# A change to a kernel

A Trainium2 kernel in raw Bass. Each change is traced through the code before it is run; then its result is given, and at the end why.

## The inputs

From the reference program:

~~~python
kernel_name = 'mk_vit_tower_cls_d1_tok_img256_r4_f965d7'
~~~

The reference program's inputs, by name, type and shape:

~~~text
x: float32 [32, 64, 64, 3]
cls_tok: float32 [1, 1, 64]
L0_tok_fc0_w: float32 [3, 32]
L0_tok_fc0_b: float32 [32]
L0_tok_sw0: float32 [32, 32, 20, 20]
L0_tok_cw0: float32 [32, 32]
L0_tok_cb0: float32 [32]
L0_tok_sw1: float32 [32, 32, 20, 20]
L0_tok_cw1: float32 [32, 32]
L0_tok_cb1: float32 [32]
L0_tok_sw2: float32 [32, 32, 20, 20]
L0_tok_cw2: float32 [32, 32]
L0_tok_cb2: float32 [32]
L0_tok_sw3: float32 [32, 32, 20, 20]
L0_tok_cw3: float32 [32, 32]
L0_tok_cb3: float32 [32]
L0_tok_fc1_w: float32 [32, 64]
L0_tok_fc1_b: float32 [64]
L0_tok_fc2_w: float32 [64, 1]
L0_tok_fc2_b: float32 [1]
L0_attn_w_qkv: float32 [64, 192]
L0_attn_b_qkv: float32 [192]
L0_attn_w_proj: float32 [64, 64]
L0_attn_b_proj: float32 [64]
L0_ffn_gate_w: float32 [64, 64]
L0_ffn_lattice_weights: float32 [64, 64, 64]
L0_ffn_out_w: float32 [64, 64]
L0_ffn_out_b: float32 [64]
L0_ffn_ln_g: float32 [64]
L0_ffn_ln_b: float32 [64]
~~~

## The kernel

This version passes the check below. Parts that the changes do not touch are left out, as marked.

~~~python
from contextlib import ExitStack
import concourse.bass as bass
from concourse import mybir
NIMG, GRID, CH, MODES, LAYERS = 32, 64, 32, 20, 4
FC = 64
RI = 2
B4 = 4
NG = 4
GIMG = B4 * NG
PASSES = NIMG // GIMG
PIX = GRID * GRID
BANK = 512
KYG = MODES // B4
KXD = MODES // B4
MIXB = KYG * KXD
KOUT = RI * MODES
Q = 32
OCT = 8
NOCT = GIMG // OCT
ROUNDS = GIMG // 2
SPW = KYG * KOUT
N_MIX = (MIXB + 3) // 4
SETS = 2
RING = 5
SLOT = [0, 1, 2, 3, 4]
LAST = MODES - B4
SPARE = 3
# ... lines 28 to 33 stand in the diff
    return max(k, 1)
def pixels_done(k):
    return max(PIXEL_ORDER.index(i) for i in range(k + 1)) + 1
FB = 4
EXPAND_AT = 4
BIAS = CH
DH0 = CH + 1
EH0 = DH0 + KOUT
TABLE = EH0 + 4 * Q
ROWN = 64
TOK = GRID + 1
HEADS, HD = 8, 8
# ... lines 46 to 50 left out
BC = 4
# ... lines 52 to 55 left out
VH = HD + 1
LW = EXPERTS + 2
SENTINEL = -3.0e38
LB = 8
LK = NIMG // LB
PAIRS = EXPERTS // 2
OUTPUT_AT = [84, 104, 136]
PROJECT_AT = [n + 2 * i for n in OUTPUT_AT for i in range(LB // BC)]
ADD_AT = [n + 2 for n in PROJECT_AT]
CENTRE_AT = [n + 6 for n in OUTPUT_AT]
# ... lines 66 to 75 stand in the diff
def logits_slot(b):
    return (b + LB) % NIMG
def part_banks(c):
    return 2 * c if c < 2 else 6
# ... lines 80 to 88 left out
    def __init__(self, sem, per_turn, unit=1, credit=0):
        self.sem, self.stride, self.unit, self.credit = sem, per_turn * unit, unit, credit
class Steps:
    def __init__(self, eng):
        self.eng, self.turn = eng, 0
    def wait(self, count, done):
        value = self.turn * count.stride + done * count.unit + count.credit
        if value > 0:
            self.eng.wait_ge(count.sem, value)
    def next(self):
        self.turn += 1
def vit_kernel(nc, coords_w, coords_c, expand0, fc0_t, tables, spec_w, fc1_w, fc1_b, fc2_w, fc2_b,
# ... lines 101 to 104 left out
    with ctx:
        def sb(name, shape, dt=F32):
            return ctx.enter_context(nc.sbuf_tensor(name, shape, dt))
        def sem(name):
            return ctx.enter_context(nc.semaphore(name))
        X = sb("X", [128, NG, B4, 4, 4, GRID])
# ... lines 111 to 115 left out
        S0 = sb("S0", [128, NOCT * SPW])
# ... lines 117 to 125 left out
        ZC = work[:, 0:2048].rearrange("p (s y c v) -> p s y c v", s=NOCT, c=CH, v=2)
# ... lines 127 to 129 left out
        FH = work[:, 4096:8192].rearrange("p (r n) -> p r n", n=BANK)
        HO = work[:, 8192:10240].rearrange("p (a b) -> p a b", a=4)
        DW = sb("DW", [128, 2, 2 * Q])
        EW = sb("EW", [128, 2 * GRID])
        ident = sb("ident", [128, 128])
        TABLES = sb("TABLES", [128, LAYERS, TABLE])
        E0 = sb("E0", [128, OCT, 128])
        F0 = sb("F0", [CH, OCT, Q])
        W0 = sb("W0", [128, OCT, CH])
        W1 = sb("W1", [128, FC])
        B1 = sb("B1", [128, 1])
        W2 = sb("W2", [128, CH])
        B2 = sb("B2", [128, 1])
# ... lines 143 to 152 left out
        PSALL = ctx.enter_context(nc.psum_tensor("PSALL", [128, 8, BANK], F32))
        PS = [PSALL[:, i, :] for i in range(8)]
        spec_bank, mix_bank = PS[2:4], PS[6:8]
        first_consts, consts = sem("columns_dft_loaded"), sem("consts_loaded")
        psum_zeroed, ring_zeroed = sem("psum_zeroed"), sem("weights_ring_zeroed")
        NF = GIMG * FB // 2
        xp_ready, c_full = Count(sem("pixels_on_partitions"), GIMG), Count(sem("columns_full"), columns_done(GIMG - 1))
        half_full = Count(sem("first_half_columns_full"), GIMG - 2)
        z_ready = Count(sem("rows_on_partitions"), GIMG)
        sp_full, sp_ready = Count(sem("sp_full"), ROUNDS), Count(sem("sp_ready"), ROUNDS)
# ... lines 163 to 171 left out
        c0_full, z0_ready = Count(sem("coords_columns_full"), 1), Count(sem("coords_rows_on_partitions"), NOCT)
        s0_full, s0_ready = Count(sem("coords_spectrum_full"), 1), Count(sem("coords_spectrum_ready"), 1)
        w0_full, w0_ready = Count(sem("fc0_pointwise_full"), 1), Count(sem("fc0_pointwise_ready"), 1)
        xw_in, xc_in = Count(sem("coords_pixels_loaded"), 1, unit=16), Count(sem("coords_loaded"), 1, unit=16)
        fc1_full, fc1_ready = Count(sem("fc1_full"), NF), Count(sem("fc1_ready"), NF)
        fc2_full, fc2_ready = Count(sem("fc2_full"), GIMG), Count(sem("fc2_ready"), GIMG)
# ... lines 178 to 215 left out
        st = sb("st", [TOK, 4, NIMG])
# ... lines 217 to 225 left out
        var_ready, dev_ready = sem("variance_ready"), sem("deviation_ready")
        centred, squared, y_ready = sem("centred"), sem("squared"), sem("layernorm_ready")
        hb_ready, hl_ready, ob_ready = sem("residual_and_bias_ready"), sem("residual_and_shift_ready"), sem("output_bias_ready")
        sum_ready, mean_ready, square_sum_ready = sem("sums_ready"), sem("means_ready"), sem("square_sums_ready")
        inverse_ready, half_ready = sem("inverse_deviations_ready"), sem("first_half_normalized")
# ... lines 231 to 252 left out
        def straight(eng, d, x, count):
            at = 64 * x + RI * B4 * d
# ... lines 255 to 257 left out
        def tail_sync(sp):
            sp.dma_start(H[1:TOK, NIMG - B4:], hidden_tokens[:, NIMG - B4:]).then_inc(last_h_in, 16)
# ... lines 260 to 267 left out
            sp.wait_ge(out_stored, 16 * LK)
        def tail_tensor(pe):
# ... lines 270 to 299 left out
            for c in range(NC + 2):
                if c < NC:
                    pe.wait_ge(y_ready, c * BC // LB + 1)
# ... lines 303 to 336 left out
            def values(b):
# ... lines 338 to 340 left out
                for h in range(HEADS):
                    at, v = (b % BC * HEADS + h) * VH, (b * HEADS + h) * VH
# ... lines 343 to 356 left out
            def gate_rows(c):
                if c < 4:
                    pe.wait_ge(pj_ready, (ROWS_AT - 5) // BC + c)
# ... lines 360 to 364 left out
                if c % 2 == 0:
                    pe.wait_ge(y_ready, LK + c * BC // LB + 1)
# ... lines 367 to 376 left out
            def score_rows(c):
                if c < 2:
                    pe.wait_ge(s_ready, NIMG - 1 + c)
                elif c == 2:
                    pe.wait_ge(lg_ready, 6)
                elif c == 4:
# ... lines 383 to 386 left out
                for i in range(BC):
                    b = c * BC + i
                    for g in range(2):
                        m = pe.transpose(PS[part_banks(c) + g][0:3 * EH, i * TOK:(i + 1) * TOK],
                                         SC3[b // LB % 2][:, b % LB, g].rearrange("p t e -> p (t e)"), ident[0:TOK, 0:TOK])
                m.then_inc(st_full, 1)
            for i in range(TAIL_STEPS):
# ... lines 394 to 401 left out
                if LAG + 1 < i < NIMG + LAG + 2 and (i - LAG - 2) % BC == BC - 1:
                    if i > ROWS_AT:
                        pe.wait_ge(lg_ready, min((i - ROWS_AT) // BC + 1, 4))
                    turn_attended((i - LAG - 2) // BC)
                if rows_step(i - 1) is not None:
                    gate_logits(rows_step(i - 1))
                if rows_step(i) is not None:
                    gate_rows(rows_step(i))
# ... lines 410 to 417 stand in the diff
            def broadcast(n):
                z, ep = n // PAIRS, n % PAIRS
                if ep == 0:
# ... lines 421 to 423 left out
                for i in range(2):
                    m = pe.matmul(PS[n % 4][64 * i:64 * i + 64, 0:ZT], SEL[:, ep % (EH // 2), 64 * i:64 * i + 64],
                                  PARTS3[:, 2 * ep // EH, z * ZT:(z + 1) * ZT],
                                  start=True, stop=True, skip_group_check=True, tile_position=(0, 64 * i))
                if n % 2:
                    m.then_inc(bc_full, 1)
            def expert_products(n):
# ... lines 431 to 434 left out
                for i in range(2):
                    m = pe.matmul(PS[4 + z % 2][64 * i:64 * i + GRID, 0:ZT], WE[:, ep + i, :], ZX[:, (n + i) % ZR, :],
                                  start=(ep == 0), stop=(ep == PAIRS - 2), tile_position=(0, 64 * i), skip_group_check=True)
# ... lines 438 to 467 left out
        def tail_scalar(act):
            act.wait_ge(tail_w, 16 * TAIL_LOADS)
            def feature_rows(c, rows, done):
                act.wait_ge(yt_full, done + c + 1)
                nc.scalar.copy(YT[0:rows, c * CT:(c + 1) * CT], PS[c % 2][0:rows, 0:CT]).then_inc(yt_ready, 1)
            def deviation(n, k):
                a = slice(k * LB, (k + 1) * LB)
                act.wait_ge(var_ready, n * LK + k + 1)
                nc.scalar.activation(st[:, 2, a], st[:, 1, a], ACT.Sqrt).then_inc(dev_ready, 1)
# ... lines 477 to 500 left out
            def exp_logits(k):
                a = slice(k * LB, (k + 1) * LB)
                act.wait_ge(le_ready, k + 1)
                nc.scalar.activation(SC[:, a], SC[:, a], ACT.Exp).then_inc(lx_ready, 1)
            def gate_rows_out(c):
                act.wait_ge(gt_full, c + 1)
                nc.scalar.copy(YT[:, c * CT:(c + 1) * CT], (PS[7] if c < 4 else PS[6])[:, 0:CT]).then_inc(gt_ready, 1)
            def gate_logits_out(c):
# ... lines 509 to 511 left out
                at = logits_slot(c * BC)
                nc.scalar.copy(LG[:, at:at + BC, 0:EXPERTS],
                               PS[7][0:TOK, 0:BC * EXPERTS].rearrange("p (b e) -> p b e", b=BC)).then_inc(lg_ready, 1)
            def high_part(c):
                t = slice(c * CT, (c + 1) * CT)
                act.wait_ge(st_full, c + 1)
                nc.scalar.copy(PARTS3[0:3 * EH, :, t], PSALL[0:3 * EH, part_banks(c):part_banks(c) + 2, 0:CT]).then_inc(high_ready, 1)
            def middle_part(c):
                t = slice(c * CT, (c + 1) * CT)
                act.wait_ge(rest_ready, c + 1)
                nc.scalar.copy(PARTS3[0:2 * EH, :, t], REST[0:2 * EH, :, t]).then_inc(mid_ready, 1)
            for i in range(TAIL_STEPS):
# ... lines 524 to 528 left out
                if 1 <= i <= NIMG:
# ... lines 530 to 532 left out
                    if b % BC == BC - 1:
                        a = slice(b - BC + 1, b + 1)
                        nc.scalar.activation(emx[:, a], smx[:, a], ACT.Exp, scale=-1.0).then_inc(em_ready, 1)
                if i >= LAG and i - LAG < NIMG:
                    b = i - LAG
                    act.wait_ge(pt_full, b + 1)
                    if b >= 2:
                        act.wait_ge(o_full, b - 1)
# ... lines 541 to 548 stand in the diff
                    gate_rows_out(rows_step(i))
                if i == CHOICE_AT + 2:
                    exp_logits(0)
                if i == PARTS_AT:
                    high_part(0)
# ... lines 554 to 565 stand in the diff
                    middle_part(2 * k)
                    high_part(2 * k + 1)
                    middle_part(2 * k + 1)
                    if k + 1 < LK:
                        exp_logits(k + 1)
# ... lines 571 to 573 left out
                if z >= 2:
                    deviation(2, z - 2)
                act.wait_ge(zx_used, (z + 1) * PAIRS // 2)
                nc.scalar.copy(LT[:, z * ZT:(z + 1) * ZT], PS[4 + z % 2][:, 0:ZT]).then_inc(lt_ready, 1)
# ... lines 578 to 580 left out
            deviation(2, LK - 1)
        def outside_sums_out(act, c):
            act.wait_ge(nv_full, c + 1)
            nc.scalar.copy(NV[:, c * BC:(c + 1) * BC, :], PS[5 + c % 2][0:TOK, 0:BC * GRID].rearrange("p (b d) -> p b d", b=BC)
                           ).then_inc(nv_ready, 1)
        def turn_out(act, c):
            act.wait_ge(ot_full, c + 1)
            nc.scalar.copy(OT[:, c % 2, :], PS[7][0:GRID, 0:CT]).then_inc(ot_ready, 1)
        def shifted_logits(eng, k):
            a = slice(k * LB, (k + 1) * LB)
            at = logits_slot(k * LB)
            eng.tensor_tensor(SC[:, a], LG[:, at:at + LB, 0:EXPERTS], M8[:, a, 0:1].broadcast_to([TOK, LB, EXPERTS]), ALU.subtract
                              ).then_inc(le_ready, 1)
        def thrice_scores(eng, k, g):
            a, thrice = slice(k * LB, (k + 1) * LB), [TOK, LB, 3, EH]
            eng.tensor_tensor(SC3[k % 2][:, :, g], SC[:, a, g * EH:(g + 1) * EH].unsqueeze(2).broadcast_to(thrice),
                              st[:, 3, a].unsqueeze(2).unsqueeze(3).broadcast_to(thrice), ALU.mult).then_inc(sc_ready, 1)
        def low_part(ops, eng, c):
            t = slice(c * CT, (c + 1) * CT)
            eng.wait_ge(mid_ready, c + 1)
            ops.tensor_tensor(PARTS3[0:EH, :, t], REST[0:EH, :, t], PARTS3[0:EH, :, t], ALU.subtract).then_inc(lo_ready, 1)
        def tail_pool(pool):
            pool.wait_ge(tail_w, 16 * TAIL_LOADS)
            def square(n, k):
                a = slice(k * LB, (k + 1) * LB)
                pool.wait_ge(centred, n * LK + k + 1)
                nc.gpsimd.tensor_tensor(Y[:, a, 1, :] if n < 2 else SQ[:, a], TMP[:, a], TMP[:, a], ALU.mult).then_inc(squared, 1)
            pool.wait_ge(mix_full.sem, PASSES * LAYERS * mix_full.stride)
# ... lines 609 to 615 left out
            def residual_and_bias(k):
                a = slice(k * LB, (k + 1) * LB)
                nc.gpsimd.tensor_tensor(H[:, a], H[:, a], BP[:].unsqueeze(1).broadcast_to([TOK, LB, GRID]), ALU.add).then_inc(hb_ready, 1)
            def weigh_outside(c):
                a = slice(c * BC, (c + 1) * BC)
# ... lines 621 to 625 left out
            def chosen_scores(k):
                a = slice(k * LB, (k + 1) * LB)
# ... lines 628 to 632 left out
            for i in range(TAIL_STEPS):
# ... lines 634 to 638 left out
                if i < 3 * SELECTED:
                    r, e = EH * (i // SELECTED), i % SELECTED * 8
                    pool.wait_ge(sub_ready, i + 1)
                    nc.gpsimd.tensor_copy(SEL[r:r + EH].rearrange("p a n -> p (a n)").rearrange("p (e n) -> p e n", e=EH)[:, e:e + 8],
                                          ident[r:r + EH, r + e:r + e + 8].unsqueeze(2).broadcast_to([EH, 8, GRID])
# ... lines 644 to 646 left out
                    pool.wait_ge(sub_ready, i + 1)
                    nc.gpsimd.memset(SEL[3 * EH:128], 0.0).then_inc(sel_ready, 1)
                    pool.wait_ge(sel_ready, i + 1)
                if i < NIMG and i % LB == 5:
# ... lines 651 to 662 stand in the diff
                nc.gpsimd.tensor_tensor(F[:, a], Y[:, a, 0, :], OB[:].unsqueeze(1).broadcast_to([TOK, LB, GRID]), ALU.add
                                        ).then_inc(ob_ready, 1)
            def residual_and_shift(k):
                a = slice(k * LB, (k + 1) * LB)
                nc.gpsimd.tensor_tensor(H[:, a], H[:, a], LNB[:].unsqueeze(1).broadcast_to([TOK, LB, GRID]), ALU.add
                                        ).then_inc(hl_ready, 1)
            for k in range(1, LK):
# ... lines 670 to 682 left out
            output_bias(LK - 1)
            residual_and_shift(LK - 1)
            pool.wait_ge(hl_ready, LK)
            for k in range(LK):
                square(2, k)
                if k < LK - 1:
                    a = slice(k * LB, (k + 1) * LB)
# ... lines 690 to 693 left out
                    nc.gpsimd.tensor_tensor(TMP[:, a], TMP[:, a], H[:, a], ALU.add).then_inc(out_ready, 1)
        def tail_vector(dve):
# ... lines 696 to 704 left out
            def centre(src, k):
# ... lines 706 to 708 left out
                nc.vector.tensor_tensor(TMP[:, a], src[:, a], over(st[:, 0, a]), ALU.subtract).then_inc(centred, 1)
            def variances(squares, n, k):
                a = slice(k * LB, (k + 1) * LB)
                dve.wait_ge(squared, n * LK + k + 1)
                link(nc.vector.reduce_sum(st[:, 1, a], squares[:, a], AX.X))
                nc.vector.tensor_scalar(st[:, 1, a], st[:, 1, a], 1.0 / GRID, EPS, ALU.mult, ALU.add).then_inc(var_ready, 1)
            def deviations(n, k):
                a = slice(k * LB, (k + 1) * LB)
                dve.wait_ge(dev_ready, n * LK + k + 1)
                link(nc.vector.reciprocal(st[:, 3, a], st[:, 2, a]))
                return a
            def first_norm(k):
                a = deviations(0, k)
                nc.vector.tensor_tensor(Y[:, a, 0, :], TMP[:, a], over(st[:, 3, a]), ALU.mult).then_inc(y_ready, 1)
            def in_head(m):
                if m in (9, 10):
                    if m == 9:
                        dve.wait_ge(fc1_full.sem, fc1_full.stride + GIMG)
# ... lines 727 to 733 left out
            def tail():
# ... lines 735 to 739 left out
                for c in range(NC):
# ... lines 741 to 748 left out
                    nc.vector.tensor_tensor(V[:, c * BC:(c + 1) * BC, :, 0:HD],
                                            heads(PS[4][0:TOK, 0:BC * GRID].rearrange("p (b d) -> p b d", b=BC)),
                                            heads(rows(BV[:], BC)), ALU.add).then_inc(v_ready, 1)
# ... lines 752 to 762 left out
                def residual(c):
# ... lines 764 to 766 left out
                    nc.vector.tensor_tensor(H[:, a, :], PS[7][0:TOK, 0:BC * GRID].rearrange("p (b d) -> p b d", b=BC),
                                            H[:, a, :], ALU.add).then_inc(pj_ready, 1)
                def choice(k, step):
                    a = slice(k * LB, (k + 1) * LB)
                    if step == 0:
# ... lines 772 to 776 left out
                    if step == 1:
# ... lines 778 to 780 left out
                    if step in (2, 3):
                        for b in range(k * LB + (step - 2) * BC, k * LB + (step - 1) * BC):
                            m = nc.vector.match_replace(LR[:, b, :], M8[:, b, :], LG[:, logits_slot(b), :], -SENTINEL)
                        link(m)
                    if step == 4:
                        at = logits_slot(k * LB)
                        nc.vector.tensor_tensor(TMP[:, a], LR[:, a, 0:EXPERTS], LG[:, at:at + LB, 0:EXPERTS], ALU.not_equal).then_inc(chosen, 1)
                    if step == 6:
                        dve.wait_ge(weighed, k + 1)
                        link(nc.vector.reduce_sum(st[:, 0, a], SC[:, a], AX.X))
                        link(nc.vector.reciprocal(st[:, 3, a], st[:, 0, a]))
                        dve.sem_inc(weight_ready, 1)
                    if step in (7, 8) and k == 0:
                        thrice_scores(nc.vector, k, step - 7)
                def rest(c):
                    t = slice(c * CT, (c + 1) * CT)
                    dve.wait_ge(high_ready, c + 1)
                    nc.vector.tensor_tensor(REST[0:2 * EH, :, t], PSALL[0:2 * EH, part_banks(c):part_banks(c) + 2, 0:CT], PARTS3[0:2 * EH, :, t], ALU.subtract
                                            ).then_inc(rest_ready, 1)
                def second_norm(k, step):
                    a = slice(k * LB, (k + 1) * LB)
                    if step == 0:
                        dve.wait_ge(pj_ready, (k + 1) * LB // BC)
                        nc.vector.reduce_sum(st[:, 0, a], H[:, a], AX.X).then_inc(sum_ready, 1)
# ... lines 805 to 827 stand in the diff
                        if i >= 4:
                            dve.wait_ge(pt_full, i - 3)
                        nc.vector.tensor_tensor(
                            PR[:, i % 4].rearrange("p (a h) t -> p a (h t)", a=2), SPR[i % 2][0:TOK],
                            BAND4[:].unsqueeze(1).broadcast_to([TOK, 2, 4 * TOK]), ALU.mult).then_inc(s_ready, 1)
                        dve.wait_ge(s_ready, i + 1)
                        nc.vector.reduce_max(smx[:, i, :], PR[:, i % 4], AX.X).then_inc(max_ready, 1)
                    if LAG + 1 <= i <= NIMG + LAG and (i - LAG - 1) % BC == BC - 1:
# ... lines 836 to 843 stand in the diff
                    if i == NIMG + 1:
                        link(nc.vector.memset(LG[:, 0:LB, EXPERTS:LW], SENTINEL))
                    if CHOICE_AT <= i <= CHOICE_AT + 8:
                        choice(0, i - CHOICE_AT)
                    if i == PARTS_AT:
                        rest(0)
                        rest(1)
                    if i == PARTS_AT + 2:
                        low_part(nc.vector, dve, 1)
                def add_projection(c):
                    a = slice(c * BC, (c + 1) * BC)
# ... lines 855 to 857 left out
                    nc.vector.tensor_tensor(F[:, a, :], PS[6 + c % 2][0:TOK, 0:BC * GRID].rearrange("p (b d) -> p b d", b=BC),
                                            F[:, a, :], ALU.add).then_inc(f_ready, 1)
# ... lines 860 to 862 left out
                def finish_last(k):
                    variances(SQ, 2, k)
                    a = deviations(2, k)
                    nc.vector.tensor_tensor(TMP[:, a], TMP[:, a], over(st[:, 3, a]), ALU.mult).then_inc(ln_ready, 1)
                for n in range(0, NZ * PAIRS, 2):
# ... lines 868 to 870 left out
                    dve.wait_ge(bc_full, n // 2 + 1)
                    if n >= ZR:
                        dve.wait_ge(zx_used, (n - ZR) // 2 + 1)
# ... lines 874 to 881 stand in the diff
                            if step <= 8:
                                choice(k, step)
                            if step in (10, 12):
                                rest(2 * k + step // 12)
                    if n in ADD_AT:
                        add_projection(ADD_AT.index(n))
                    if n in CENTRE_AT:
                        centre_last(CENTRE_AT.index(n))
                    if n in FINISH_AT:
                        finish_last(FINISH_AT.index(n))
                for c in range(len(ADD_AT), NC):
                    add_projection(c)
                centre_last(LK - 1)
                finish_last(LK - 1)
                a = slice(NIMG - LB, NIMG)
                dve.wait_ge(ln_ready, LK)
                link(nc.vector.tensor_tensor(TMP[:, a], TMP[:, a], rows(LNG[:], LB), ALU.mult))
                nc.vector.tensor_tensor(TMP[:, a], TMP[:, a], H[:, a], ALU.add).then_inc(last_ready, 1)
# ... lines 900 to 902 left out
        def _(sp):
# ... lines 904 to 907 left out
            for dst, src in [(DW, dft_w), (TABLES, tables)]:
                sp.dma_start(dst[:], src).then_inc(first_consts, 16)
            for dst, src in [(E0, expand0), (F0, fc0_t), (EW, idft_w), (ident, ident_in),
                             (W1, fc1_w), (B1, fc1_b), (W2, fc2_w), (B2, fc2_b)]:
                sp.dma_start(dst[:], src).then_inc(consts, 16)
            sp.wait_ge(ring_zeroed, 1)
            turn, passes = Steps(sp), Steps(sp)
            def load_piece(kxd, layer):
                slot = SLOT[kxd]
                if slot in SLOT[:kxd]:
                    turn.wait(piece_used, SLOT.index(slot) + 1)
                else:
                    turn.wait(piece_used, -SLOT[::-1].index(slot))
# ... lines 921 to 949 left out
            for p in range(PASSES):
# ... lines 951 to 958 left out
                for n in range(NG):
                    if p == PASSES - 1 and n == 1:
                        sp.wait_ge(ho_out.sem, ho_out.stride)
                        sp.dma_start(H[0:1], cls_rows).then_inc(h_in, 16)
                        sp.dma_start(H[1:TOK, 0:GIMG], hidden_tokens[:, 0:GIMG]).then_inc(h_in, 16)
                    if p == PASSES - 1 and n == NG - 1:
                        sp.wait_ge(ho_out.sem, ho_out.stride + 128 * n)
                        sp.dma_start(H[1:TOK, GIMG:NIMG - B4], hidden_tokens[:, GIMG:NIMG - B4]).then_inc(middle_h_in, 16)
                    passes.wait(fc2_ready, B4 * (n + 1))
                    for d in range(4):
                        for q in range(2):
                            sp.dma_start(
                                hid_scr[p, n].rearrange("b (j q d n) -> q d j b n", j=2, q=2, d=4)[q, d],
                                HO[Q * d:Q * d + 2, :, 256 * q:256 * q + 256]).then_inc(ho_out.sem, 16)
                passes.next()
            sp.wait_ge(ho_out.sem, PASSES * NG * 128)
            tail_sync(sp)
        @block.tensor
        def _(pe):
# ... lines 978 to 982 left out
            turn, cols, passes, firsts = Steps(pe), Steps(pe), Steps(pe), Steps(pe)
# ... lines 984 to 995 left out
            def columns(s):
# ... lines 997 to 1004 left out
                for h in range(2):
                    for j in range(2):
                        for image, p in ((s, 0), (s, 2), (s - 1, 1), (s - 1, 3)):
                            if 2 <= image < GIMG:
                                m = pe.matmul(PS[pair_of(image) + p // 2][64 * j:64 * j + 64, p % 2 * 256:p % 2 * 256 + 256],
                                              DW[Q * p:Q * p + Q, h, :],
                                              XP[image][Q * p:Q * p + Q, h, 4 * j:4 * j + 4].rearrange("p u c v -> p c u v"),
                                              start=(h == 0), stop=(h == 1), skip_group_check=True, tile_position=(Q * p, 64 * j))
                                if image == s:
                                    first = m
                if s < GIMG:
# ... lines 1016 to 1018 left out
            def dft_rows(l, bank, at, z):
                for kyg in range(KYG):
                    for y in range(2):
                        m = pe.matmul(bank[64 * y:64 * y + 64, at + kyg * KOUT:at + kyg * KOUT + ROWN],
                                      z[:, 2 * kyg + y].rearrange("p c v -> p (c v)"), TABLES[:, l, DH0:DH0 + ROWN],
                                      start=True, stop=True, skip_group_check=True, tile_position=(0, 64 * y))
                return m
            def rows(l, k):
                r = k // 2
                cols.wait(z_ready, k + 1)
                if k % 2 == 0:
                    if r < 2:
                        turn.wait(x_ready, 0)
                    else:
                        turn.wait(sp_ready, r - 1)
                m = dft_rows(l, spec_bank[r % 2], k % 2 * SPW, Z[k % 4])
                if k % 2:
                    m.then_inc(sp_full.sem, 1)
            def forward(l):
                for s in range(2, GIMG + 1):
                    columns(s)
                    rows(l, s - 2)
                rows(l, GIMG - 1)
# ... lines 1042 to 1066 stand in the diff
                    firsts.next()
            def mix():
                for blk in range(MIXB):
                    kxd, kyg, job = blk // KYG, blk % KYG, blk // 4
                    if blk == 0:
                        turn.wait(sp_ready, ROUNDS)
# ... lines 1073 to 1076 left out
                    for q in range(B4):
                        c = (4 * kyg + q) * CH
                        m = pe.matmul(mix_bank[job % 2][32 * q:32 * q + RI * GIMG, (blk % 4) * 128:(blk % 4 + 1) * 128],
                                      SPEC[:, kyg, 4 * kxd + q, :], pieces[SLOT[kxd]][:, :, c:c + CH],
                                      start=True, stop=True, tile_position=(0, 32 * q))
                    if kyg == KYG - 1:
                        m.then_inc(piece_used.sem, 1)
                    if blk % 4 == 3 or blk == MIXB - 1:
                        if kyg == KYG - 1:
                            m = pe.matmul(mix_bank[job % 2][32 * q:32 * q + RI * GIMG, (blk % 4) * 128:(blk % 4 + 1) * 128],
                                          SPEC[:, kyg, 4 * kxd + q, :], pieces[SLOT[kxd]][:, :, c:c + CH],
                                          start=True, stop=True, tile_position=(0, 32 * q))
                        m.then_inc(mix_full.sem, 1)
            def inverse_rows(l, n, y):
# ... lines 1091 to 1094 left out
                elif y == 0:
# ... lines 1096 to 1106 left out
            def pointwise(l, n, t):
                for half in range(2):
                    if n or t:
                        turn.wait(x_ready, 2 * (2 * n + t) - 1 + half)
                    elif l == 0:
                        passes.wait(xc_in, 1)
                    for z in range(2):
                        p, bank = 2 * z + half, PS[2 * half + z]
# ... lines 1115 to 1151 left out
            def keep_busy(count):
                for i in range(count):
                    pe.matmul(PS[4], ident[:], work[:, 0:BANK], start=True, stop=True)
            def layer(p, l):
# ... lines 1156 to 1162 left out
                for n in range(NG):
                    for t in range(SETS):
                        if n == NG - 1 and t and l < LAYERS - 1:
                            two_columns()
                        if n == NG - 1 and t and l == LAYERS - 1 and p + 1 < PASSES:
                            first_columns_dft()
                        if n or t:
                            pointwise(l, n, t)
                        if n or t:
                            inverse_columns(n, t)
                        else:
# ... lines 1174 to 1185 stand in the diff
                for l in range(1, LAYERS):
                    layer(p, l)
# ... lines 1188 to 1222 stand in the diff
        @block.scalar
        def _(act):
            act.sem_inc(x_ready.sem, x_ready.credit)
            turn, passes, firsts = Steps(act), Steps(act), Steps(act)
            def spectrum(r, banks):
                turn.wait(sp_full, r + 1)
                nc.scalar.copy(
                    SPEC[:].rearrange("p k m (r y x n) -> p n x y (k m) r", r=RI, x=2, n=NG)[:, r // 2, r % 2],
                    banks[r % 2][:, 0:2 * SPW].rearrange("p (b n r) -> p b n r", b=2, r=RI)
                ).then_inc(sp_ready.sem, 1)
            def mixed(p, l):
                for j in range(N_MIX):
                    turn.wait(mix_full, j + 1)
                    w = min(BANK, MIXB * 128 - j * BANK)
                    nc.scalar.copy(MIXED[:, j * BANK:j * BANK + w].rearrange("p (n o v) -> p n v o", o=CH, v=2),
                                   mix_bank[j % 2][:, 0:w].rearrange("p (n v o) -> p n v o", o=CH, v=2)).then_inc(mix_ready.sem, 1)
# ... lines 1239 to 1241 left out
                straight(act, KXD - 1, 0, straight_in)
            def activated(l, n, t, p):
                turn.wait(x_full, 4 * n + 2 * t + p + 1)
                nc.scalar.activation(
# ... lines 1246 to 1254 stand in the diff
                    for r in range(ROUNDS):
                        spectrum(r, spec_bank)
                mixed(p, l)
                for n in range(NG):
# ... lines 1259 to 1265 stand in the diff
                for l in range(LAYERS):
                    layer(p, l)
                    turn.next()
                for m in range(GIMG):
                    for e in range(2):
                        k = 2 * m + e
                        passes.wait(fc1_full, k + 1)
# ... lines 1273 to 1285 stand in the diff
        def _(dve):
            for i in range(8):
                z = nc.vector.memset(PS[i], 0.0)
# ... lines 1289 to 1291 left out
            turn, cols, passes, firsts = Steps(dve), Steps(dve), Steps(dve), Steps(dve)
            def pixels_onto_partitions(k):
                n, b = k // B4, k % B4
# ... lines 1295 to 1311 left out
                nc.vector.transpose(XP[k].rearrange("p h u c v -> p (h u) v c"),
                                    X[:, n, b].rearrange("p q c (h w) -> p h (q c) w", h=2)).then_inc(xp_ready.sem, 1)
            def rows_onto_partitions(z, bank, b):
                return nc.vector.transpose(
                    z.rearrange("p y c v -> p c y v"),
                    PSALL[:, bank:bank + 4, 256 * b:256 * b + 256].rearrange("p k (c g) -> p c k g", c=CH))
            def image_rows_onto_partitions(z, bank):
                return nc.vector.transpose(
                    z.rearrange("p y c v -> p c y v"),
                    PSALL[:, bank:bank + 2, :].rearrange("p b (k c g) -> p c (b k) g", k=2, c=CH))
            def first_rows_onto_partitions():
# ... lines 1323 to 1331 stand in the diff
                    turn.wait(ih_full, 2 * n + y + 1)
                    if n >= 2 and y == 0:
                        turn.wait(x_full, 4 * (n - 1))
                nc.vector.transpose(G[:, n % 2, 2 * x + y].rearrange("p h o v -> p o h v"),
                                    PSALL[:, 4 + 2 * x:6 + 2 * x, :].rearrange("p k (h o v) -> p (k h) o v", o=CH, v=2)
                                    .rearrange("p h o v -> p o h v")
                                    ).then_inc(g_ready.sem, 1)
            def layer(l):
                if l:
                    for k in range(GIMG):
# ... lines 1342 to 1350 left out
                for n in range(NG):
                    for y in range(2):
                        for x in range(2):
                            inverse_rows_out(n, y, x)
                        if l + 1 < LAYERS:
                            for k in PIXELS_IN_INVERSE[2 * n + y]:
# ... lines 1357 to 1363 stand in the diff
                for l in range(1, LAYERS):
                    layer(l)
                    turn.next()
                    cols.next()
                if p + 1 < PASSES:
                    first_rows_onto_partitions()
# ... lines 1370 to 1381 stand in the diff
                passes.next()
            tail()
        @block.gpsimd
        def _(pool):
# ... lines 1386 to 1394 left out
            for p in range(PASSES):
# ... lines 1396 to 1405 left out
def constants():
# ... lines 1407 to 1412 left out
    dft_w = np.zeros((4, Q, 2, RI, Q))
    for h in range(2):
        dft_w[:, :, h, 0, 0:MODES], dft_w[:, :, h, 1, 0:MODES] = cos[Q * h:Q * h + Q], -sin[Q * h:Q * h + Q]
# ... lines 1416 to 1442 left out
def layout(inputs):
# ... lines 1444 to 1465 left out
    for l in range(LAYERS):
        table[:, l, 0:CH], table[:, l, BIAS] = np.tile(tok[f"cw{l}"].T, (4, 1)), np.tile(tok[f"cb{l}"], 4)
# ... lines 1468 to 1493 left out
def program(nc, arrays):
    args = [nc.dram_tensor(f"in_{n}", arrays[n].shape, F32, kind="ExternalInput").ap() for n in INS]
    args.append(nc.dram_tensor("spec_scr", (NG, KXD, B4 * RI * B4, MODES * CH), F32).ap())
    args.append(nc.dram_tensor("hid_scr", (PASSES, NG, B4, PIX), F32).ap())
    args.append(nc.dram_tensor("out", (NIMG, TOK, GRID), F32, kind="ExternalOutput").ap())
# ... lines 1499 to 1507 left out
~~~

## The check

Each version is built for the chip and then run in the instruction-level simulator with its race detector on. The run must end, and the outputs must be finite and agree with the reference within bounds. A version can fail by a data race, a semaphore race, a deadlock, NaN or inf, wrong values, a read of memory that it has not written, or a refusal by the build. The simulator fills memory that was never written with NaN and refuses most reads of bytes that still belong to an earlier tile.

## Change 1, to the kernel above

~~~diff
--- before.py
+++ after.py
@@ -28,6 +28,10 @@
 PIXELS_IN_INVERSE = [[], [], [], [2], [3], [0, 1], [4, 5], [6, 7, 8, 9, 10, 11]]
 PIXELS_AFTER = [[], [12], [], [], [13], [], [], [14], [], [], [15], [], [], [], [], []]
 PIXEL_ORDER = [k for slot in PIXELS_IN_INVERSE + PIXELS_AFTER for k in slot]
+def head_pair(k):
+    return (2, 4, 6)[k % 3]
+def head_banks(p):
+    return 2 if p == PASSES - 1 else 1
 def pair_of(k):
     return (0, 4, 6)[(k - 2) % 3]
 def columns_done(k):
@@ -66,10 +70,17 @@
 FINISH_AT = [n + 12 for n in OUTPUT_AT]
 ZR = 6
 LN_STEP = 13
-ROWS_AT, CHOICE_AT, PARTS_AT = 22, 28, 37
-TAIL_STEPS = 40
-ROWS_PAIRS = [2, 5, 15, 18]
-NORM_PAIRS = [1, 2, 4, 5]
+ROWS_AT, CHOICE_AT, PARTS_AT = 26, 32, 41
+TAIL_STEPS = 44
+ROWS_PAIRS = [3, 5, 15, 18]
+NORM_STEPS = {}
+for k in (0, 1):
+    for s in (0, 1, 2, 5, 6, 8, 9, 10):
+        NORM_STEPS.setdefault(LN_STEP + LB * k + s, []).append((k, s))
+for i, k, s in ((29, 2, 0), (30, 2, 1), (31, 2, 2), (41, 2, 5), (41, 2, 6), (42, 3, 0), (43, 3, 1), (43, 3, 2)):
+    NORM_STEPS.setdefault(i, []).append((k, s))
+NORM_PAIRS = {0: [(2, 8), (2, 9)], 1: [(2, 10)], 3: [(3, 5)], 4: [(3, 6)], 7: [(3, 8), (3, 9)], 8: [(3, 10)]}
+SPARE_PRODUCTS = {37: 1, 38: 1, 39: 1, 40: 2, 41: 5}
 CHOICE_PAIRS = [None] + [[first + s * span // 12 for s in range(13)] for first, span in ((0, 12), (13, 14), (28, 12))]
 def rows_step(i):
     return (i - ROWS_AT) // BC if ROWS_AT <= i < ROWS_AT + 4 * BC and (i - ROWS_AT) % BC == 0 else None
@@ -410,8 +421,8 @@
                 if i == PARTS_AT:
                     score_rows(0)
                     score_rows(1)
-            for i in range(4):
-                pe.matmul(PS[5], ident[:], TABLES[:, :, 0:128], start=True, stop=True)
+                for s in range(SPARE_PRODUCTS.get(i, 0)):
+                    pe.matmul(PS[5], ident[:], TABLES[:, :, 0:128], start=True, stop=True)
             pe.wait_ge(we_in, 16)
             pe.wait_ge(sel_ready, 3 * SELECTED + 1)
             pe.wait_ge(zeros_set, 2)
@@ -541,8 +552,8 @@
                     nc.scalar.copy(PT[:, b % 2].rearrange("p (a h) t -> p a (h t)", a=2), PTP[0:TOK]).then_inc(pt_ready, 1)
                 if LAG + 1 < i < NIMG + LAG + 2 and (i - LAG - 2) % BC == BC - 1:
                     turn_out(act, (i - LAG - 2) // BC)
-                if LN_STEP + 6 <= i < TAIL_STEPS and (i - LN_STEP - 6) % LB == 0:
-                    deviation(1, (i - LN_STEP - 6) // LB)
+                if i in (LN_STEP + 7, LN_STEP + LB + 7):
+                    deviation(1, (i - LN_STEP) // LB)
                 if rows_step(i - 1) is not None:
                     gate_logits_out(rows_step(i - 1))
                 if rows_step(i) is not None:
@@ -554,12 +565,13 @@
                     high_part(1)
                     middle_part(0)
                     middle_part(1)
+                    deviation(1, 2)
+            exp_logits(1)
             gate_rows_out(4)
             gate_logits_out(4)
-            exp_logits(1)
-            deviation(1, LK - 1)
             gate_rows_out(5)
             gate_logits_out(5)
+            deviation(1, LK - 1)
             for z in range(NZ):
                 for k in [z + 1] if z + 1 < LK else []:
                     high_part(2 * k)
@@ -651,12 +663,13 @@
                     residual_and_bias(i // LB)
                 if BC <= i <= NIMG and i % BC == min(1, NIMG - i):
                     weigh_outside(i // BC - 1)
-                if LN_STEP < i < LN_STEP + LK * LB and (i - LN_STEP - 2) % LB == 0:
-                    square(1, (i - LN_STEP - 2) // LB)
+                if i in (LN_STEP + 3, LN_STEP + LB + 3, LN_STEP + 2 * LB + 3):
+                    square(1, (i - LN_STEP) // LB)
                 if i == CHOICE_AT + 5:
                     chosen_scores(0)
                 if i == PARTS_AT + 1:
                     low_part(nc.gpsimd, pool, 0)
+                    square(1, LK - 1)
             def output_bias(k):
                 a = slice(k * LB, (k + 1) * LB)
                 pool.wait_ge(lo_ready, 2 * k + 2)
@@ -805,23 +818,24 @@
                     if step == 1:
                         dve.wait_ge(sum_ready, k + 1)
                         nc.vector.tensor_scalar(st[:, 0, a], st[:, 0, a], 1.0 / GRID, None, ALU.mult).then_inc(mean_ready, 1)
+                    if step == 2:
                         dve.wait_ge(mean_ready, k + 1)
                         nc.vector.tensor_tensor(TMP[:, a], H[:, a], over(st[:, 0, a]), ALU.subtract).then_inc(centred, 1)
-                    if step == 4:
+                    if step == 5:
                         dve.wait_ge(squared, LK + k + 1)
                         nc.vector.reduce_sum(st[:, 1, a], Y[:, a, 1, :], AX.X).then_inc(square_sum_ready, 1)
-                    if step == 5:
+                    if step == 6:
                         dve.wait_ge(square_sum_ready, k + 1)
                         nc.vector.tensor_scalar(st[:, 1, a], st[:, 1, a], 1.0 / GRID, EPS, ALU.mult, ALU.add).then_inc(var_ready, 1)
-                    if step in (7, 8):
-                        if step == 7:
-                            dve.wait_ge(dev_ready, LK + k + 1)
-                            nc.vector.reciprocal(st[:, 3, a], st[:, 2, a]).then_inc(inverse_ready, 1)
-                            dve.wait_ge(inverse_ready, k + 1)
-                        at = slice(k * LB + (step - 7) * BC, k * LB + (step - 6) * BC)
+                    if step == 8:
+                        dve.wait_ge(dev_ready, LK + k + 1)
+                        nc.vector.reciprocal(st[:, 3, a], st[:, 2, a]).then_inc(inverse_ready, 1)
+                    if step in (9, 10):
+                        dve.wait_ge(inverse_ready, k + 1)
+                        at = slice(k * LB + (step - 9) * BC, k * LB + (step - 8) * BC)
                         nc.vector.tensor_tensor(Y[:, at], TMP[:, at].unsqueeze(2).broadcast_to([TOK, BC, 2, GRID]),
                                                 st[:, 3, at].unsqueeze(2).unsqueeze(3).broadcast_to([TOK, BC, 2, GRID]), ALU.mult
-                                                ).then_inc(half_ready if step == 7 else y_ready, 1)
+                                                ).then_inc(half_ready if step == 9 else y_ready, 1)
                 for i in range(TAIL_STEPS):
                     if i < NIMG:
                         dve.wait_ge(s_full, i + 1)
@@ -836,8 +850,8 @@
                         attended((i - LAG - 1) // BC)
                     if LAG + 2 < i < NIMG + LAG + 3 and (i - LAG - 3) % BC == BC - 1:
                         residual((i - LAG - 3) // BC)
-                    for k in range(LK):
-                        second_norm(k, i - LN_STEP - k * LB)
+                    for k, step in NORM_STEPS.get(i, []):
+                        second_norm(k, step)
                     if i == CHOICE_AT - 1:
                         dve.wait_ge(ho_out.sem, PASSES * ho_out.stride)
                         link(nc.vector.memset(LG[:, LB:NIMG, EXPERTS:LW], SENTINEL))
@@ -874,8 +888,8 @@
                     nc.vector.tensor_tensor(ZX[:, n % ZR:n % ZR + 2, :], PSALL[:, n % 4:n % 4 + 2, 0:ZT],
                                             YT[:, z * ZT:(z + 1) * ZT].unsqueeze(1).broadcast_to([128, 2, ZT]), ALU.mult
                                             ).then_inc(zx_ready, 1)
-                    if n // 2 in NORM_PAIRS:
-                        second_norm(LK - 1, (4, 5, 7, 8)[NORM_PAIRS.index(n // 2)])
+                    for k, step in NORM_PAIRS.get(n // 2, []):
+                        second_norm(k, step)
                     for k in range(1, LK):
                         if n // 2 in CHOICE_PAIRS[k]:
                             step = CHOICE_PAIRS[k].index(n // 2)
@@ -1042,25 +1056,28 @@
             def first_columns_dft():
                 firsts.wait(xw_in, 1)
                 dft_columns(PS[4:8], [COORDS[:, i] for i in range(NOCT)]).then_inc(c0_full.sem, 1)
-            def first_pointwise():
+            def first_pointwise(bank):
                 for i in range(OCT):
                     for p in range(4):
-                        m = pe.matmul(PS[3][Q * p:Q * p + Q, i * CH:(i + 1) * CH], F0[:, i, :], TABLES[0:CH, 0, 0:CH],
+                        m = pe.matmul(PS[bank][Q * p:Q * p + Q, i * CH:(i + 1) * CH], F0[:, i, :], TABLES[0:CH, 0, 0:CH],
                                       start=True, stop=True, tile_position=(0, Q * p))
                 m.then_inc(w0_full.sem, 1)
-            def first_rows(s):
+            def first_rows(s, bank):
                 firsts.wait(z0_ready, s + 1)
-                m = dft_rows(0, PS[2], s * SPW, ZC[:, s])
+                m = dft_rows(0, PS[bank], s * SPW, ZC[:, s])
                 if s == NOCT - 1:
                     m.then_inc(s0_full.sem, 1)
-            def first_expand(r):
+            def first_expand(r, banks):
                 if r == 0:
                     firsts.wait(s0_ready, 1)
                     firsts.wait(w0_ready, 1)
-                if r >= 2:
-                    turn.wait(sp_ready, r - 1)
+                if banks is spec_bank:
+                    if r >= 2:
+                        turn.wait(sp_ready, r - 1)
+                elif r:
+                    turn.wait(sp_ready, r)
                 for i in range(2 * r, 2 * r + 2):
-                    m = pe.matmul(PS[2 + r % 2][:, i % 2 * SPW:(i % 2 + 1) * SPW], E0[:, i % OCT, :],
+                    m = pe.matmul(banks[r % 2][:, i % 2 * SPW:(i % 2 + 1) * SPW], E0[:, i % OCT, :],
                                   S0[:, i // OCT * SPW:(i // OCT + 1) * SPW], start=True, stop=True)
                 m.then_inc(sp_full.sem, 1)
                 if r == ROUNDS - 1:
@@ -1174,12 +1191,21 @@
                             first_columns(l)
                         if n + 1 < NG:
                             inverse_rows(l, n + 1, t)
+            def head_first(p, tiles):
+                for j in range(2):
+                    for image, d in tiles:
+                        if image < GIMG:
+                            m = pe.matmul(PS[head_pair(2 * image + d // 2) + d % 2][FC * j:FC * (j + 1), :], W1[Q * d:Q * d + Q, :],
+                                          X[Q * d:Q * d + Q, image // B4, image % B4, 2 * j:2 * j + 2].rearrange("p q c w -> p (q c w)"),
+                                          start=True, stop=True, tile_position=(Q * d, FC * j))
+                            if j and d % 2:
+                                m.then_inc(fc1_full.sem, 1)
             first_columns_dft()
-            first_pointwise()
+            first_pointwise(3)
             for s in range(NOCT):
-                first_rows(s)
+                first_rows(s, 2)
             for r in range(ROUNDS):
-                first_expand(r)
+                first_expand(r, spec_bank)
             for p in range(PASSES):
                 layer(p, 0)
                 turn.next()
@@ -1188,35 +1214,31 @@
                     turn.next()
                 turn.wait(x_ready, 0)
                 turn.wait(g_ready, 0)
+                head_first(p, [(0, 0), (0, 1)])
                 for m0 in range(GIMG + 1):
+                    if m0:
+                        passes.wait(fc1_ready, 2 * m0)
                     if m0 < GIMG:
-                        for d in range(4):
-                            k = 2 * m0 + d // 2
-                            if d == 0 and m0 == 0 and p + 1 < PASSES:
-                                firsts.wait(z0_ready, NOCT)
-                            if d % 2 == 0 and k >= 2:
-                                passes.wait(fc1_ready, k - 1)
-                            for j in range(2):
-                                m = pe.matmul(PS[4 + d][FC * j:FC * (j + 1), :], W1[Q * d:Q * d + Q, :],
-                                              X[Q * d:Q * d + Q, m0 // B4, m0 % B4, 2 * j:2 * j + 2].rearrange("p q c w -> p (q c w)"),
-                                              start=True, stop=True, tile_position=(Q * d, FC * j))
-                            if d % 2:
-                                m.then_inc(fc1_full.sem, 1)
+                        if m0 == 0 and p + 1 < PASSES:
+                            firsts.wait(z0_ready, NOCT)
+                        head_first(p, [(m0, 2), (m0 + 1, 0), (m0, 3), (m0 + 1, 1)])
                     if m0:
-                        if m0 >= 3:
-                            passes.wait(fc2_ready, m0 - 2)
-                        passes.wait(fc1_ready, 2 * m0)
+                        banks = head_banks(p)
+                        if m0 > banks:
+                            passes.wait(fc2_ready, m0 - banks)
                         for i in range(FB):
-                            m = pe.matmul(PS[(m0 - 1) % 2][32 * i:32 * i + 32, :], W2[:], FH[:, (m0 - 1) % 2 * FB + i, :],
+                            m = pe.matmul(PS[(m0 - 1) % banks][32 * i:32 * i + 32, :], W2[:], FH[:, (m0 - 1) % 2 * FB + i, :],
                                           start=True, stop=True, tile_position=(0, 32 * i))
                         m.then_inc(fc2_full.sem, 1)
                     if p + 1 < PASSES:
                         if m0 == 0:
-                            first_pointwise()
+                            first_pointwise(1)
                         if m0 in (1, 2):
-                            first_rows(m0 - 1)
+                            if m0 == 1:
+                                firsts.wait(w0_ready, 1)
+                            first_rows(m0 - 1, 1)
                         if EXPAND_AT <= m0 < EXPAND_AT + ROUNDS:
-                            first_expand(m0 - EXPAND_AT)
+                            first_expand(m0 - EXPAND_AT, [PS[1], PS[1]])
                 passes.wait(fc2_ready, GIMG)
                 passes.next()
             tail_tensor(pe)
@@ -1246,9 +1268,9 @@
                     X[:, n].rearrange("p b (z d) c w -> p d z b (c w)", z=2)[:, p, :, :, 2 * t * GRID:2 * (t + 1) * GRID],
                     PSALL[:, 2 * p:2 * p + 2, :].rearrange("p z (b n) -> p z b n", b=B4),
                     ACT.Gelu, bias=TABLES[:, l, BIAS:BIAS + 1]).then_inc(x_ready.sem, 1)
-            def first_spectrum():
+            def first_spectrum(bank):
                 firsts.wait(s0_full, 1)
-                nc.scalar.copy(S0[:], PS[2][:, 0:NOCT * SPW]).then_inc(s0_ready.sem, 1)
+                nc.scalar.copy(S0[:], PS[bank][:, 0:NOCT * SPW]).then_inc(s0_ready.sem, 1)
                 firsts.next()
             def layer(p, l):
                 if l:
@@ -1259,7 +1281,7 @@
                     for t in range(SETS):
                         for d in range(2):
                             activated(l, n, t, d)
-            first_spectrum()
+            first_spectrum(2)
             for r in range(ROUNDS):
                 spectrum(r, spec_bank)
             for p in range(PASSES):
@@ -1273,13 +1295,13 @@
                         if m >= 2 and e == 0:
                             passes.wait(fc2_full, m - 1)
                         s = k % 4 * 2
-                        nc.scalar.activation(FH[:, s:s + 2, :], PSALL[:, 4 + 2 * e:6 + 2 * e, :], ACT.Gelu, bias=B1[:, 0:1]
+                        nc.scalar.activation(FH[:, s:s + 2, :], PSALL[:, head_pair(k):head_pair(k) + 2, :], ACT.Gelu, bias=B1[:, 0:1]
                                              ).then_inc(fc1_ready.sem, 1)
                     if p + 1 < PASSES:
                         if m == 2:
-                            first_spectrum()
+                            first_spectrum(1)
                         if EXPAND_AT <= m < EXPAND_AT + ROUNDS:
-                            spectrum(m - EXPAND_AT, spec_bank)
+                            spectrum(m - EXPAND_AT, [PS[1], PS[1]])
                 passes.next()
             tail_scalar(act)
         @block.vector
@@ -1323,9 +1345,9 @@
                 firsts.wait(c0_full, 1)
                 for s in range(NOCT):
                     rows_onto_partitions(ZC[:, s], 4, s).then_inc(z0_ready.sem, 1)
-            def first_weights():
+            def first_weights(bank):
                 firsts.wait(w0_full, 1)
-                nc.vector.tensor_copy(W0[:].rearrange("p a b -> p (a b)"), PS[3][:, 0:OCT * CH]).then_inc(w0_ready.sem, 1)
+                nc.vector.tensor_copy(W0[:].rearrange("p a b -> p (a b)"), PS[bank][:, 0:OCT * CH]).then_inc(w0_ready.sem, 1)
                 firsts.next()
             def inverse_rows_out(n, y, x):
                 if x == 0:
@@ -1357,7 +1379,7 @@
                                 pixels_onto_partitions(k)
             in_head, tail = tail_vector(dve)
             first_rows_onto_partitions()
-            first_weights()
+            first_weights(3)
             for p in range(PASSES):
                 layer(0)
                 turn.next()
@@ -1370,12 +1392,12 @@
                 for m in range(GIMG):
                     if m % 4 == 0 and m:
                         passes.wait(ho_out, m // 4)
-                    if m == 1 and p + 1 < PASSES:
-                        first_weights()
+                    if m == 0 and p + 1 < PASSES:
+                        first_weights(1)
                     if p == PASSES - 1:
                         in_head(m)
                     passes.wait(fc2_full, m + 1)
-                    nc.vector.tensor_scalar(HO[:, m % 4, :], PS[m % 2], B2[:, 0:1], None, ALU.add
+                    nc.vector.tensor_scalar(HO[:, m % 4, :], PS[m % head_banks(p)], B2[:, 0:1], None, ALU.add
                                             ).then_inc(fc2_ready.sem, 1)
                 if p + 1 < PASSES:
                     passes.wait(ho_out, NG)
~~~

### Trace

Step 1. Hunks in diff order.
- Constants: `head_pair` (banks 2, 4, 6) and `head_banks` are added.
- Tail constants: ROWS_AT 22→26, CHOICE_AT 28→32, PARTS_AT 37→41, TAIL_STEPS 40→44; `NORM_STEPS`, new `NORM_PAIRS`, `SPARE_PRODUCTS`, and the first of ROWS_PAIRS 2→3.
- PE tail: filler matmuls to PS[5] move into the loop.
- ACT tail: `deviation(1, ·)` and `exp_logits(1)` move.
- Pool: `square(1, ·)` runs at i = 16, 24, 32, 42.
- DVE: `second_norm` steps become 0,1,2,5,6,8,9,10, called from tables.
- PE firsts take a bank argument; `first_expand` gets other sp_ready waits.
- PE head: fc1 uses three bank pairs and runs half an image ahead; fc2 uses one or two banks.
- ACT and DVE: matching bank arguments; `first_weights` moves to m = 0.

Step 2. fc1 banks. The prologue `head_first(p, [(0, 0), (0, 1)])` gives k = 0 in banks 2, 3 and one increment at j = 1, d = 1. At m0 = 0, tiles (0,2),(1,0),(0,3),(1,1) put k = 1 in banks 4, 5 and k = 2 in 6, 7; (0,3) increments before (1,1), so the count stays in k order. At m0 = 1, k = 3 reuses 2, 3 and k = 4 reuses 4, 5, whose readers were k = 0 and 1; `passes.wait(fc1_ready, 2 * m0)` is 2. In general k = 2m0+1 and 2m0+2 replace 2m0-2 and 2m0-1, and 2*m0 covers both. At m0 = 15 image 16 is skipped, leaving k = 31. The total is 32 = NF. ACT reads `head_pair(k)`, the same map.

Step 3. First use of those banks. Banks 2, 3 held pointwise outputs; `turn.wait(x_ready, 0)` covers them. Banks 4 to 7 held inverse data (`turn.wait(g_ready, 0)`), and in pass 0 the coordinate columns, whose reader is covered by `firsts.wait(z0_ready, NOCT)` before the m0 = 0 tiles. The prologue touches only 2, 3. The Trainium skill's PSUM page warns about two row tiles in one bank: in each call the (image, d) tiles have distinct banks, and j changes only the column tile.

Step 4. fc2 banks. Pass 0 uses PS[0] alone: m0 = 2 waits `fc2_ready` 1, m0 = 16 waits 15. The last pass alternates PS[0], PS[1]: m0 = 3 waits 1. DVE reads `PS[m % head_banks(p)]`, which agrees. FH slot m%2 is rewritten after `fc2_full` m-1, issued at m0 = m-1, before PE needs k = 2m. No cycle.

Step 5. PS[1] in pass 0. Writes are `first_pointwise(1)` at m0 = 0, read by `first_weights(1)`; `first_rows(0, 1)` follows `firsts.wait(w0_ready, 1)`. Row columns end at 200+160+64 = 424, under 512. ACT copies PS[1] after `s0_full` (m0 = 2) at m = 2. `first_expand(0)` at m0 = 4 waits s0_ready. For r ≥ 1, does the identity test choose properly? The list `[PS[1], PS[1]]` is not spec_bank, so `turn.wait(sp_ready, r)` applies, so the previous round has been copied. The startup call passes the spec_bank object and keeps r-1 with two banks. DVE at m = 0 waits w0_full before fc2_full 1; PE issues pointwise at m0 = 0 without needing DVE's head. ACT at m = 4 waits sp_full 1 after k = 9, while PE reached m0 = 4 on fc1_ready 8 and fc2_ready 3. At m0 = 11 r = 7 waits 7, served by ACT at m = 10. No deadlock.

Step 6. The next pass begins after `passes.wait(fc2_ready, GIMG)`, which implies every fc1 read; `mix` waits sp_ready ROUNDS, so PS[1] is free too. `in_head` waits fc1_full stride+16: still k ≤ 15, images 0 to 7 all read.

Step 7. Norm counters. k = 0: i = 13,14,15,18,19,21,22,23; k = 1: eight later; k = 2: 29,30,31,41,41, then pair 0 (8, 9), pair 1 (10); k = 3: 42,43,43, pairs 3,4,7,7,8. All semaphores are thus counted in k order. Step 2 waits mean_ready, 6 waits square_sum_ready, and 9 and 10 wait inverse_ready, so each same-engine dependence has a semaphore, which the Vector engine page says it needs.

Step 8. Norm cross-engine waits. Pool i = 16 needs centred 5, DVE i = 15; 24 needs 23; 32 needs 31. DVE (2,5) at 41 needs squared 7, pool i = 32. Pool i = 42 issues low_part(0) first, then `square(1, LK - 1)` needs centred 8 from DVE i = 43, which waits only for mid_ready and its own semaphores. ACT deviation at i = 20 needs var from DVE 19; at 28 from 27; DVE (·,8) at 21 and 29 follow. At 41 ACT runs high and middle parts, then `deviation(1, 2)`: var_ready 7 comes from DVE i = 41 before its `rest`. No cycle.

Step 9. Residual counts: (2,0) at 29 needs pj_ready 6, (3,0) at 42 needs 8. LAG is left out; old step 0 ran at 13+8k with the same residual schedule, and 29 is the old k = 2 step, while 42 is later than the old 37. `(ROWS_AT - 5) // BC` goes from 4 to 5, exactly one BC period, so gate_rows(3) at 38 asks pj_ready 8, the most there is. The phase against turns and residuals on PS[7] is unchanged, and `min((i - ROWS_AT) // BC + 1, 4)` shifts with it.

Step 10. gate_rows: c = 0 at 26 needs y_ready 5 (DVE 23); c = 2 at 34 needs 6 (DVE 31). choice(0) at 32 follows logits at 27 and 31. `st[:, 0]`, `st[:, 3]` and TMP are reused by choice: k = 0 from 32 after 23, k = 1 in pairs after 31, k = 2 from pair 13 after pair 1, k = 3 from pair 28 after pair 8. No overlap.

Step 11. After the loop, could ACT stall PE? The PE main loop is left out; ROWS_PAIRS suggests gate_rows(4) at pair 3, needing y_ready 7 from DVE pair 1. DVE pair 0 needs dev_ready 7, given at ACT i = 41. `exp_logits(1)` needs le_ready 2, from Pool's `shifted_logits`, which follows the first step of choice(1), in about pairs 0 to 2, before any rows 4 output. Then outputs 4 and 5, then `deviation(1, LK - 1)` with var_ready 8 from DVE pair 4; DVE pair 7 waits for it after its zx_ready increment, so PE can reach pair 6. c = 6 at pair 15 needs y_ready 8, pair 8.

Step 12. Fillers to PS[5] at 37 to 41. Which readers might remain? The printed PS[5] reader is `outside_sums_out`; PTP's bank is not printed. NV feeds weighing, then attention, and PT feeds values; the turn of the last block precedes i = 37 if LAG is 3, as the residual steps fit. The remaining residual is on PS[7]; score_rows at 41 uses 0 to 3. Operands are the former ones, and width 4*128 = 512 fits. The waits for PTP are in unprinted lines, so this stays a small uncertainty.

Step 13. No fault was followed to a failure. The riskiest new access is the PS[1] reuse by the one-bank expand, closed by `turn.wait(sp_ready, r)`; next are the fillers. The forecast is that the version will pass.

Verdict before the run: it passes the check (chance of passing: 85 in 100).

### Result

The version passed the check. It also gave the right result on a Trainium2 chip.

## Why change 1 passed

A near version deadlocked:

~~~text
DeadlockException: Deadlock detected!
simulate(): machine quiescent with 33 timeline(s) still parked — deadlock:
  core 0 I-11754: parked on SemWait { wait: SyncWait { sync_type: semaphore, id: 210, ant_name: Some("gate_rows_full"), wait_mode: sem_ge_imm, wait_value: Some(1), wait_reg: None }, receive_overhead_ns: 8 }
  core 0 I-12981: parked on SemWait { wait: SyncWait { sync_type: semaphore, id: 191, ant_name: Some("scores_full"), wait_mode: sem_ge_imm, wait_value: Some(28), wait_reg: None }, receive_overhead_ns: 11 }
[cut]
~~~

From that version to this one:

~~~diff
--- before.py
+++ after.py
@@ -74,6 +74,10 @@
 TAIL_STEPS = 44
 ROWS_PAIRS = [3, 5, 15, 18]
-NORM_STEPS = {LN_STEP + LB * k + s: [(k, s)] for k in (0, 1) for s in (0, 1, 2, 5, 6, 8, 9, 10)}
-NORM_STEPS |= {29: [(2, 0)], 30: [(2, 1)], 31: [(2, 2)], 41: [(2, 5), (2, 6)], 42: [(3, 0)], 43: [(3, 1), (3, 2)]}
+NORM_STEPS = {}
+for k in (0, 1):
+    for s in (0, 1, 2, 5, 6, 8, 9, 10):
+        NORM_STEPS.setdefault(LN_STEP + LB * k + s, []).append((k, s))
+for i, k, s in ((29, 2, 0), (30, 2, 1), (31, 2, 2), (41, 2, 5), (41, 2, 6), (42, 3, 0), (43, 3, 1), (43, 3, 2)):
+    NORM_STEPS.setdefault(i, []).append((k, s))
 NORM_PAIRS = {0: [(2, 8), (2, 9)], 1: [(2, 10)], 3: [(3, 5)], 4: [(3, 6)], 7: [(3, 8), (3, 9)], 8: [(3, 10)]}
 SPARE_PRODUCTS = {37: 1, 38: 1, 39: 1, 40: 2, 41: 5}
~~~

The easiest place to break was the table that now schedules the norm. With LN_STEP 13 and LB 8, the (0, 8), (0, 9) and (0, 10) entries share i = 21, 22 and 23 with (1, 0), (1, 1) and (1, 2). The (1, 8) to (1, 10) entries share 29 to 31 with (2, 0) to (2, 2). The line that keeps both is `NORM_STEPS.setdefault(i, []).append((k, s))`, together with its twin inside the k loop, and `for k, step in NORM_STEPS.get(i, []):` runs every entry.

The near version's comprehension kept one list per key, so the later entry replaced the earlier one, and `|=` replaced three more. Six steps vanished. Without (0, 10) and (1, 10) nothing raises y_ready from 4 to 5 before (2, 10) in pair 1, after the loop, and PE's gate_rows(0) at i = 26 asks `LK + c * BC // LB + 1` = 5. PE's own park is cut from the message, so it is likely there. The printed parks fit: gate_rows_full 1 is ACT's `act.wait_ge(gt_full, c + 1)` at c = 0, and scores_full 28 is DVE's `dve.wait_ge(s_full, i + 1)` at i = 27, likely.

The rule comes from the code: an awaited count must have all its increments issued. The moved fc1 banks are held by `passes.wait(fc1_ready, 2 * m0)`, and the single-bank expand by `turn.wait(sp_ready, r)`.

The trace in hindsight. Steps 7 and 10 decided it: they place (0, 10) at i = 23 and meet y_ready 5 at i = 26. The step numbers are right, but the trace never noted that slots 21 to 23 and 29 to 31 hold two entries each, nor quoted `setdefault`, so the line that mattered was used without being tested.

Step 12 is false in "The printed PS[5] reader is `outside_sums_out`": the tail's LT copy from `PS[4 + z % 2]` reads PS[5] as well, later, at odd z.

Steps 11 and 12 rested on left-out lines (PE's use of ROWS_PAIRS, LAG, PTP's bank). The pass and the chip run settle that the fillers and those pair positions did no harm here.

To carry over. When a regular schedule is turned into a table keyed by step, work out the keys by hand and check that steps of different blocks falling on one key are all kept, and that each awaited count still gets its increments.
